# A change to a kernel

A Trainium2 kernel in raw Bass. Each change is traced through the code before it is run; then its result is given, and at the end why.

## The inputs

From the reference program:

~~~python
kernel_name = 'mk_seq_postln_d1_jaxref_r8_26aad3'
_drawn_inputs = setup_inputs
def setup_inputs(seed: int=0):
    np.random.seed(seed)
    _w = jnp.asarray
    def _L0_attn_setup():
        import jax, jax.numpy as jnp
        import numpy as np
        import math
        NUM_HEADS = 8
        D_HEAD = 128
        DEPTH = 1
        LAMBDA_INIT = 0.8 - 0.6 * math.exp(-0.3 * DEPTH)
        EPS = 1e-05
        key = jax.random.key(seed)
        ks = jax.random.split(key, 10)
        B, N, D = (2, 256, 128)
        s = 0.02
        return {'X': jax.random.normal(ks[0], (B, N, D), jnp.float32), 'Wq': jax.random.normal(ks[1], (2 * D_HEAD * NUM_HEADS, D), jnp.float32) * s, 'Wk': jax.random.normal(ks[2], (2 * D_HEAD * NUM_HEADS, D), jnp.float32) * s, 'Wv': jax.random.normal(ks[3], (2 * D_HEAD * NUM_HEADS, D), jnp.float32) * s, 'Wo': jax.random.normal(ks[4], (D, 2 * D_HEAD * NUM_HEADS), jnp.float32) * s, 'lambda_q1': jax.random.normal(ks[5], (NUM_HEADS, D_HEAD), jnp.float32) * 0.1, 'lambda_k1': jax.random.normal(ks[6], (NUM_HEADS, D_HEAD), jnp.float32) * 0.1, 'lambda_q2': jax.random.normal(ks[7], (NUM_HEADS, D_HEAD), jnp.float32) * 0.1, 'lambda_k2': jax.random.normal(ks[8], (NUM_HEADS, D_HEAD), jnp.float32) * 0.1, 'rms_scale': jnp.ones((2 * D_HEAD,), jnp.float32)}
    _L0_attn_in = _L0_attn_setup()
    def _L0_ffn_setup():
        import jax, jax.numpy as jnp
        import numpy as np
        NUM_EXPERTS = 8
        EXPERT_CAPACITY = 2.0
        key = jax.random.key(seed)
        k1, k2, k3, k4 = jax.random.split(key, 4)
        B, T, C, H, E = (4, 512, 128, 512, NUM_EXPERTS)
        x = jax.random.normal(k1, (B, T, C), jnp.float32)
        gate_w = jax.random.normal(k2, (C, E), jnp.float32) * 0.02
        w1 = jax.random.normal(k3, (E, C, H), jnp.float32) * 0.02
        w2 = jax.random.normal(k4, (E, H, C), jnp.float32) * 0.02
        return {'x': x, 'gate_w': gate_w, 'w1': w1, 'w2': w2}
    _L0_ffn_in = _L0_ffn_setup()
    _d = {'L0_attn_X': _L0_attn_in['X'], 'L0_attn_Wq': _L0_attn_in['Wq'], 'L0_attn_Wk': _L0_attn_in['Wk'], 'L0_attn_Wv': _L0_attn_in['Wv'], 'L0_attn_Wo': _L0_attn_in['Wo'], 'L0_attn_lambda_q1': _L0_attn_in['lambda_q1'], 'L0_attn_lambda_k1': _L0_attn_in['lambda_k1'], 'L0_attn_lambda_q2': _L0_attn_in['lambda_q2'], 'L0_attn_lambda_k2': _L0_attn_in['lambda_k2'], 'L0_attn_rms_scale': _L0_attn_in['rms_scale'], 'L0_ffn_gate_w': _L0_ffn_in['gate_w'], 'L0_ffn_w1': _L0_ffn_in['w1'], 'L0_ffn_w2': _L0_ffn_in['w2']}
    _x0 = _d['L0_attn_X']
    _d['L0_attn_X'] = jax.random.normal(jax.random.fold_in(jax.random.key(seed), 1), (2, 1024, 128), dtype=_x0.dtype)
    del _x0
    return _d
def setup_inputs(seed=0):
    import zlib
    import numpy as np
    out = dict(_drawn_inputs(seed))
    spreads = {'L0_attn_rms_scale': (1.0, 0.2)}
    factors = {'L0_attn_lambda_k2': 3.025, 'L0_ffn_gate_w': 5.373, 'L0_ffn_w1': 4.805, 'L0_ffn_w2': 4.739}
    for name, (base, spread) in spreads.items():
        noise = np.random.default_rng([zlib.crc32(name.encode()), seed]).standard_normal(out[name].shape)
        drawn = base * np.exp(spread * noise) if base else spread * noise
        out[name] = jnp.asarray(drawn.astype(out[name].dtype))
    for name, factor in factors.items():
        out[name] = (out[name] * factor).astype(out[name].dtype)
    return out
~~~

## The kernel

This version passes the check below. Parts that the changes do not touch are left out, as marked.

~~~python
import concourse.bass as bass
from concourse import mybir
from contextlib import ExitStack
import math
F32 = mybir.dt.float32
F32R = mybir.dt.float32r
I32 = mybir.dt.int32
BF16 = mybir.dt.bfloat16
ALU = mybir.AluOpType
ACT = mybir.ActivationFunctionType
AX = mybir.AxisListType
def need(eng, sem, value):
    if isinstance(value, int) and value <= 0:
        return
    eng.wait_ge(sem, value)
def build(nc, X, Wq, Wk, Wv, Wo, lq1, lk1, lq2, lk2, rms_scale, gate_w, w1, w2, out):
    B, N, D = X.shape
    H, DH = lq1.shape
    DV = 2 * DH
    E = gate_w.shape[1]
    F = w1.shape[2]
    P = 128
    QT = N // P
    KT = N // P
    TPH = B * QT
    GT = 4
    GPH = TPH // GT
    NC = 512
    NCH = N // NC
    PER = KT // GT
    CAP = int(2.0 * N / E)
    LAMBDA_INIT = 0.8 - 0.6 * math.exp(-0.3)
    SCALE = 1.0 / math.sqrt(DH)
    EPS = 1e-5
    WWN = DV + D
    FT = F // P
    CT = CAP // P
    NB = B * CT
    XW = D + E
    XSLOTS = 7
    SL = B * CAP
    assert CAP % P == 0 and SL == NC and FT == 4
    R = B * E
    REP = P // R
    LB = REP.bit_length() - 1
    LEVELS = 30 // LB
    LEVELS_PT = 5
    assert LEVELS * LB == 30 and LEVELS % LEVELS_PT == 0
    LAG_T = 1
    LAG_U = 6
    LAG_O = 10
    LAG_Y = 11
    AT_QB, AT_WT, AT_WP, AT_M, AT_QA = (1, 2), 4, 6, 9, (11, 13)
    AT_LN = (18, 19, 20, 21, 22)
    AT_WW = 10
    ctx = ExitStack()
    with ctx:
        def sb(name, shape, dt=F32):
            return ctx.enter_context(nc.sbuf_tensor(name, shape, dt))
        def ps(name, shape, dt=F32):
            return ctx.enter_context(nc.psum_tensor(name, shape, dt))
        def sem(name):
            return ctx.enter_context(nc.semaphore(name))
        xres = sb("xres", [P, TPH, D])
        xk_hi = sb("xk_hi", [P, TPH, D], F32R)
        xk_lo = sb("xk_lo", [P, TPH, D], F32R)
        xt_hi = sb("xt_hi", [P, B * N], F32R)
        xt_lo = sb("xt_lo", [P, B * N], F32R)
        q_hi = sb("q_hi", [P, B, 2, N], F32R)
        q_lo = sb("q_lo", [P, B, 2, N], F32R)
        prob = sb("prob", [P, 2, 2, N])
        attn = sb("attn", [P, 2, N])
        at32 = sb("at32", [P, 2, N])
        at_hi = sb("at_hi", [P, 2, KT, NC], F32R)
        at_lo = sb("at_lo", [P, 2, KT, NC], F32R)
        u_hi = sb("u_hi", [P, NC], F32R)
        u_lo = sb("u_lo", [P, NC], F32R)
        wq_s = sb("wq_s", [P, 2, D])
        wk_s = sb("wk_s", [P, 2, D])
        wv_s = sb("wv_s", [P, 2, D])
        wo_s = sb("wo_s", [P, DV])
        wot_s = sb("wot_s", [P, 2, D])
        m_hi = sb("m_hi", [P, 2, D], F32R)
        m_lo = sb("m_lo", [P, 2, D], F32R)
        wwn_hi = sb("wwn_hi", [P, WWN], F32R)
        wwn_lo = sb("wwn_lo", [P, WWN], F32R)
        ww_hi = sb("ww_hi", [P, WWN], F32R)
        ww_lo = sb("ww_lo", [P, WWN], F32R)
        rms_c = sb("rms_c", [P, 2])
        rms_raw = sb("rms_raw", [P, 2])
        ident = sb("ident", [P, P])
        ones = sb("ones", [P, P])
        neg_half = sb("neg_half", [P, TPH])
        lam_in = sb("lam_in", [H, 4, DH])
        lam_pr = sb("lam_pr", [H, 2, DH])
        lam_s = sb("lam_s", [H, 4])
        lam_d = sb("lam_d", [H, H])
        neglam = sb("neglam", [P, H])
        neglam_h = sb("neglam_h", [P, 1])
        negmax = sb("negmax", [P, 2, 2])
        psum1 = sb("psum1", [P, TPH])
        psum2 = sb("psum2", [P, 2])
        rs2 = sb("rs2", [P, 2])
        coef = sb("coef", [P, 2])
        osq = sb("osq", [P, 2, DV])
        ssq = sb("ssq", [P, 2])
        es1 = sb("es1", [P, 2])
        s1sq = sb("s1sq", [P, TPH])
        eps_c = sb("eps_c", [P, 1])
        var_o = sb("var_o", [P, 2])
        fac = sb("fac", [P, 2])
        x1 = xres
        acc_t = prob[:, 0].rearrange("p m n -> p (m n)")
        sq = attn[:, :, :].rearrange("p a n -> p (a n)").rearrange("p (t d) -> p t d", d=D)
        w_hi = at_hi[:, :, :, :].rearrange("p g k n -> p (g k n)").rearrange("p (e w f c) -> p e w f c", w=2, f=FT, c=P)
        w_lo = at_lo[:, :, :, :].rearrange("p g k n -> p (g k n)").rearrange("p (e w f c) -> p e w f c", w=2, f=FT, c=P)
        xs_hi = [xk_hi[:, n * NB:(n + 1) * NB, :].rearrange("p t d -> p (t d)") for n in range(2)]
        xs_lo = [xk_lo[:, n * NB:(n + 1) * NB, :].rearrange("p t d -> p (t d)") for n in range(2)]
        gelu = attn[:, :, :].rearrange("p a (c n) -> p (a c) n", n=SL)
        g_hi = [q_hi[:, n].rearrange("p m (c n) -> p (m c) n", n=SL) for n in range(2)]
        g_lo = [q_lo[:, n].rearrange("p m (c n) -> p (m c) n", n=SL) for n in range(2)]
        yt = osq[:, :, :].rearrange("p a n -> p (a n)")
        xg = prob[:, :, :, :].rearrange("p a m n -> p (a m n)")[:, 0:XSLOTS * NB * XW].rearrange(
            "p (s k c) -> p s k c", k=NB, c=XW)
        yr = [at32[:, n, 0:SL].rearrange("p (k d) -> p k d", d=D) for n in range(2)]
        late = sb("late", [P, 2 * N])
        late_b = late[:, :].bitcast(BF16)
        bd = late_b[:, 0:R * P].rearrange("p (e b t) -> p e b t", b=B, t=P)
        sgn = late_b[:, R * P:2 * R * P].rearrange("p (s r t) -> p s r t", s=2, t=P)
        pick = sb("pick", [P, CAP], BF16)
        slot_row = sb("slot_row", [P, CAP])
        slot_neg = sb("slot_neg", [P, CT])
        slot_row_i = sb("slot_row_i", [P, CAP], I32)
        slot_col_i = sb("slot_col_i", [P, CT], I32)
        tok_j = sb("tok_j", [P, 1], I32)
        tok_b = sb("tok_b", [P, 1], I32)
        tok_0 = sb("tok_0", [P, 1])
        tok_rows = sb("tok_rows", [P, E, B], BF16)
        idx = sb("idx", [P, CT, R], I32)
        red = sb("red", [P, NB, E])
        gelu_first = sb("gelu_first", [P, 1])
        gate_s = sb("gate_s", [D, E])
        stat = sb("stat", [P, 4, TPH])
        ln_eps = sb("ln_eps", [P, TPH])
        pr = sb("pr", [P, QT, R])
        pst = sb("pst", [P, 3, TPH])
        pr_rep = prob[:, 1, 0, :]
        rows = prob[:, 1, 1, :]
        tie = attn[:, 1, :]
        vals, gt, eq, ec, keep, sel, lc = (attn[:, 0, n * P:(n + 1) * P] for n in range(7))
        cumg = sb("cumg", [P, P], BF16)
        begun = slot_row_i[:, :].bitcast(F32)
        grp = sb("grp", [P, P])
        tri = sb("tri", [P, P])
        base = sb("base", [P, 1], I32)
        base_j = sb("base_j", [P, 1], I32)
        cand = sb("cand", [P, 1], I32)
        jcur = sb("jcur", [P, 1], I32)
        step = sb("step", [P, 1], I32)
        pw = sb("pw", [P, 1])
        cnt = sb("cnt", [P, 1])
        hit = sb("hit", [P, 1])
        n_gt = sb("n_gt", [P, 1])
        n_eq = sb("n_eq", [P, 1])
        n_sel = sb("n_sel", [P, 1])
        lim = sb("lim", [P, 1])
        off = sb("off", [P, 1])
        end = sb("end", [P, 1])
        w_dram = nc.dram_tensor("w_dram", (R, N), F32).ap()
        xg_dram = nc.dram_tensor("xg_dram", (B * N, XW), F32).ap()
        acc_dram = nc.dram_tensor("acc_dram", (B * N, D), F32).ap()
        ring = [ps("ring_a", [P, N]), ps("ring_b", [P, N])]
        t_ps = ps("t_ps", [P, N])
        u_ps = ps("u_ps", [P, NC])
        o_ps = ps("o_ps", [P, NC])
        x1t_ps = [t_ps, ring[1]]
        xs_ps = [u_ps, o_ps]
        x_in = [sem(f"x_in{b}") for b in range(B)]
        qk_in, vo_in, lam_in_s, rms_in = sem("qk_in"), sem("vo_in"), sem("lam_in_s"), sem("rms_in")
        const_ready = sem("const_ready")
        xt_ready, xt_hi_done, xt_split = sem("xt_ready"), sem("xt_hi_done"), sem("xt_split")
        xk_hi_done, xk_split = sem("xk_hi_done"), sem("xk_split")
        lam_prod, lam_sum, lam_exp, lam_diag, lam_ps = (
            sem("lam_prod"), sem("lam_sum"), sem("lam_exp"), sem("lam_diag"), sem("lam_ps"))
        lam_ready, lam_head, rms_ready = sem("lam_ready"), sem("lam_head"), sem("rms_ready")
        m_ready, m_hi_done, m_split = sem("m_ready"), sem("m_hi_done"), sem("m_split")
        q_ready, q_hi_done, q_split = sem("q_ready"), sem("q_hi_done"), sem("q_split")
        wt_ready, wt_hi_done, wt_split = sem("wt_ready"), sem("wt_hi_done"), sem("wt_split")
        wp_ready, wp_hi_done, wp_split, ww_installed = (
            sem("wp_ready"), sem("wp_hi_done"), sem("wp_split"), sem("ww_installed"))
        scores_ready, negmax_ready, prob_ready = sem("scores_ready"), sem("negmax_ready"), sem("prob_ready")
        rs2_ready, coef_ready, attn_ready = sem("rs2_ready"), sem("coef_ready"), sem("attn_ready")
        t_ready, t_copied, at_hi_done, at_split = sem("t_ready"), sem("t_copied"), sem("at_hi_done"), sem("at_split")
        u_ready, u_hi_done, u_split = sem("u_ready"), sem("u_hi_done"), sem("u_split")
        s1sq_ready, s1sq_last, last_hi_done = sem("s1sq_ready"), sem("s1sq_last"), sem("last_hi_done")
        o_ready, ssq_ready, es1_ready, var_ready, fac_ready, y_added = (
            sem("o_ready"), sem("ssq_ready"), sem("es1_ready"), sem("var_ready"), sem("fac_ready"), sem("y_added"))
        out_done = sem("out_done")
        eps_ready, ln_sum, ln_mean, ln_cent, ln_sq, ln_ssq, ln_var, ln_fac, ln_done = (
            sem("eps_ready"), sem("ln_sum"), sem("ln_mean"), sem("ln_cent"), sem("ln_sq"), sem("ln_ssq"),
            sem("ln_var"), sem("ln_fac"), sem("ln_done"))
        gate_in, x1t_ready, x1t_copied = sem("gate_in"), sem("x1t_ready"), sem("x1t_copied")
        gate_ready, gate_step, gate_exp, rows_ready, rows_copied = (
            sem("gate_ready"), sem("gate_step"), sem("gate_exp"),
            sem("rows_ready"), sem("rows_copied"))
        topk_const, const_step, cand_ready, cnt_ready, hit_ready, votes_ready, step_ready = (
            sem("topk_const"), sem("const_step"), sem("cand_ready"), sem("cnt_ready"), sem("hit_ready"),
            sem("votes_ready"), sem("step_ready"))
        next_ready, tie_step, w_stored, vals_in = sem("next_ready"), sem("tie_step"), sem("w_stored"), sem("vals_in")
        lim_ready, off_ready, pick_ready, bd_ready, tok_ready = (
            sem("lim_ready"), sem("off_ready"), sem("pick_ready"), sem("bd_ready"), sem("tok_ready"))
        cum_ready, sgn_ready, red_ready, idx_ready = (
            sem("cum_ready"), sem("sgn_ready"), sem("red_ready"), sem("idx_ready"))
        xg_stored, pn_stored, acc_stored, scattered = (
            sem("xg_stored"), sem("pn_stored"), sem("acc_stored"), sem("scattered"))
        w_in = [sem(f"w_in{n}") for n in range(2)]
        xg_in = [sem(f"xg_in{e}") for e in range(E)]
        x2_in = [sem(f"x2_in{b}") for b in range(B)]
        w_hi_done, w_split = sem("w_hi_done"), sem("w_split")
        xs_ready, xs_hi_done, xs_split, up_ready, gelu_ready = (
            sem("xs_ready"), sem("xs_hi_done"), sem("xs_split"), sem("up_ready"), sem("gelu_ready"))
        g_hi_done, g_split, down_ready, yt_copied, y_ready, y_scaled = (
            sem("g_hi_done"), sem("g_split"), sem("down_ready"), sem("yt_copied"), sem("y_ready"), sem("y_scaled"))
        ticked = sem("ticked")
        def q_index(h, which, m):
            return 4 * h + (2 if which == "b" else 0) + m
        def o_bank(r, last):
            if not last or r < TPH - LAG_O:
                return o_ps[:, :]
            return ring[r % 4 // 2][:, (r % 2) * NC:(r % 2 + 1) * NC]
        def up_bank(f):
            return ring[f // 2][:, (f % 2) * SL:(f % 2 + 1) * SL]
        def raw_of(e):
            return at32[:, e % 2, :].rearrange("p (w f c) -> p w f c", w=2, f=FT)
        def exists(h, r, first):
            return not (first and r < 0)
        block = ctx.enter_context(nc.Block())
        def heads(eng, slot):
            for i in range(TPH):
                slot(0, i, True, False, False)
            with eng.Fori(1, H - 1) as h:
                for i in range(TPH):
                    slot(h, i, False, False, False)
            for i in range(TPH):
                slot(H - 1, i, False, True, False)
            for i in range(TPH, TPH + LAG_Y):
                slot(H - 1, i, False, True, True)
        @block.sync
        def _(sp):
            for b in range(B):
                sp.dma_start(xres[:, b * QT:(b + 1) * QT, :],
                             X[b].rearrange("(t p) d -> p t d", p=P)).then_inc(x_in[b], 16)
            wq_v = Wq.rearrange("(h m e) d -> h e m d", m=2, e=P)
            wk_v = Wk.rearrange("(h m e) d -> h e m d", m=2, e=P)
            wv_v = Wv.rearrange("(h m e) d -> h e m d", m=2, e=P)
            wo_v = Wo.rearrange("d (h e) -> h d e", e=DV)
            def load_qk(h):
                sp.dma_start(wq_s[:, :, :], wq_v[bass.ds(h, 1)].rearrange("a e m d -> (a e) m d")).then_inc(qk_in, 16)
                sp.dma_start(wk_s[:, :, :], wk_v[bass.ds(h, 1)].rearrange("a e m d -> (a e) m d")).then_inc(qk_in, 16)
            def load_vo(h):
                sp.dma_start(wv_s[:, :, :], wv_v[bass.ds(h, 1)].rearrange("a e m d -> (a e) m d")).then_inc(vo_in, 16)
                sp.dma_start(wo_s[:, :], wo_v[bass.ds(h, 1)].rearrange("a d e -> (a d) e")).then_inc(vo_in, 16)
            load_qk(0)
            load_vo(0)
            for n, v in enumerate((lq1, lk1, lq2, lk2)):
                sp.dma_start(lam_in[:, n, :], v).then_inc(lam_in_s, 16)
            with nc.allow_non_contiguous_dma(reason="256 numbers, once"):
                sp.dma_start(rms_raw[:, :], rms_scale.rearrange("(m e) -> e m", e=P)).then_inc(rms_in, 16)
            with sp.Fori(1, H) as h:
                sp.wait_ge(m_ready, h)
                load_qk(h)
                sp.wait_ge(wp_ready, h)
                load_vo(h)
            sp.dma_start(gate_s[:, :], gate_w).then_inc(gate_in, 16)
            w1_v = w1.rearrange("e c (f m) -> e c f m", m=P)
            w2_v = w2.rearrange("e (f p) c -> e p f c", p=P)
            def load_w(e):
                if e > 1:
                    sp.wait_ge(w_split, 2 * (e - 1))
                sp.dma_start(raw_of(e)[:, 0], w1_v[e]).then_inc(w_in[e % 2], 16)
                sp.dma_start(raw_of(e)[:, 1], w2_v[e]).then_inc(w_in[e % 2], 16)
            def store_x1(b):
                sp.wait_ge(ln_done, b + 1)
                s = slice(b * QT, (b + 1) * QT)
                sp.dma_start(xg_dram[b * N:(b + 1) * N, 0:D].rearrange("(t p) d -> p t d", p=P),
                             x1[:, s, :]).then_inc(xg_stored, 16)
                sp.dma_start(acc_dram[b * N:(b + 1) * N, :].rearrange("(t p) d -> p t d", p=P),
                             x1[:, s, :]).then_inc(acc_stored, 16)
            sp.wait_ge(at_split, H * TPH)
            load_w(0)
            load_w(1)
            store_x1(0)
            load_w(2)
            store_x1(1)
            load_w(3)
            load_w(4)
            sp.wait_ge(gate_step, 5)
            with nc.allow_non_contiguous_dma(reason="8 numbers a token, once"):
                for b in range(B):
                    sp.dma_start(xg_dram[b * N:(b + 1) * N, D:XW].rearrange("(t p) e -> p t e", p=P),
                                 pr[:, :, b * E:(b + 1) * E]).then_inc(pn_stored, 16)
            sp.wait_ge(rows_copied, 2)
            sp.dma_start(w_dram, rows[0:P:REP, :]).then_inc(w_stored, 16)
            load_w(5)
            sp.wait_ge(w_stored, 16)
            sp.dma_start(vals, w_dram.rearrange("r (j t) -> (r j) t", t=P)).then_inc(vals_in, 16)
            load_w(6)
            load_w(7)
            sp.wait_ge(scattered, 16 * NB * E)
            for b in range(B):
                sp.dma_start(x1[:, b * QT:(b + 1) * QT, :],
                             acc_dram[b * N:(b + 1) * N, :].rearrange("(t p) d -> p t d", p=P)).then_inc(x2_in[b], 16)
            for b in range(B):
                sp.wait_ge(ln_done, B + b + 1)
                sp.dma_start(out[b].rearrange("(t p) d -> p t d", p=P),
                             x1[:, b * QT:(b + 1) * QT, :]).then_inc(out_done, 16)
            sp.wait_ge(out_done, 16 * B)
        @block.gpsimd
        def _(pool):
            pool.memset(ident[:, :], 0.0).then_inc(const_ready, 1)
            pool.memset(ones[:, :], 1.0).then_inc(const_ready, 1)
            pool.memset(neg_half[:, :], -0.5).then_inc(const_ready, 1)
            pool.memset(eps_c[:, :], EPS * DV).then_inc(const_ready, 1)
            pool.wait_ge(const_ready, 4)
            pool.affine_select(out=ident[:, :], in_=ident[:, :], compare_op=ALU.not_equal, fill=1.0, base=0,
                               pattern=[[-1, P]], channel_multiplier=1).then_inc(const_ready, 1)
            pool.memset(ln_eps[:, :], EPS * D).then_inc(eps_ready, 1)
            pool.wait_ge(eps_ready, 1)
            def ln_factors(n):
                c = slice((n % B) * QT, (n % B + 1) * QT)
                pool.wait_ge(ln_ssq, n + 1)
                pool.tensor_tensor(stat[:, 1, c], stat[:, 1, c], ln_eps[:, c], ALU.add).then_inc(ln_var, 1)
                pool.wait_ge(ln_var, n + 1)
                pool.tensor_tensor(stat[:, 2, c], stat[:, 1, c], neg_half[:, c], ALU.pow).then_inc(ln_fac, 1)
            pool.iota(jcur[:, :], pattern=[[0, 1]], base=0, channel_multiplier=1).then_inc(topk_const, 1)
            pool.iota(slot_row_i[:, :], pattern=[[1, CAP]], base=0, channel_multiplier=0).then_inc(topk_const, 1)
            pool.iota(slot_col_i[:, :], pattern=[[P, CT]], base=0, channel_multiplier=1).then_inc(topk_const, 1)
            pool.memset(grp[:, :], 1.0).then_inc(topk_const, 1)
            pool.memset(base[:, :], 0).then_inc(topk_const, 1)
            pool.memset(pw[:, :], float(2 ** (LB * (LEVELS - 1)))).then_inc(topk_const, 1)
            by_group = grp[:, :].rearrange("p (g j) -> p g j", j=REP)
            pool.wait_ge(topk_const, 6)
            pool.affine_select(out=by_group, in_=by_group, compare_op=ALU.is_ge, fill=0.0, base=0,
                               pattern=[[-REP, R], [0, REP]], channel_multiplier=1).then_inc(topk_const, 1)
            pool.wait_ge(topk_const, 7)
            pool.affine_select(out=by_group, in_=by_group, compare_op=ALU.is_ge, fill=0.0, base=REP - 1,
                               pattern=[[REP, R], [0, REP]], channel_multiplier=-1).then_inc(topk_const, 1)
            pool.wait_ge(topk_const, 8)
            pool.affine_select(out=tri[:, :], in_=grp[:, :], compare_op=ALU.is_gt, fill=0.0, base=0,
                               pattern=[[1, P]], channel_multiplier=-1).then_inc(topk_const, 1)
            for b in range(B):
                pool.wait_ge(xk_hi_done, b + 1)
                s = slice(b * QT, (b + 1) * QT)
                pool.tensor_tensor(xk_lo[:, s, :], xres[:, s, :], xk_hi[:, s, :].bitcast(F32),
                                   ALU.subtract).then_inc(xk_split, 1)
            def slot(h, i, first, last, tail):
                t = TPH * h + i
                r = i - LAG_T
                if exists(h, r, first) and r < (TPH - 1 if last else TPH):
                    tt, par, g = t - LAG_T, r % 2, (r // GT) % 2
                    need(pool, t_copied, tt + 1)
                    gabs = GPH * h + r // GT
                    if not (first and r // GT < 2):
                        pool.wait_ge(u_ready, gabs - 1)
                    s1 = psum1[:, r % TPH:r % TPH + 1]
                    pool.tensor_tensor(s1sq[:, r % TPH:r % TPH + 1], s1, s1, ALU.mult).then_inc(s1sq_ready, 1)
                    c = slice((r % GT) * P, (r % GT + 1) * P)
                    src = at32[:, par, :].rearrange("p (k q) -> p k q", q=P)
                    pool.tensor_scalar(at_hi[:, g, :, c], src, 1.0, 0.0, ALU.mult, ALU.add).then_inc(at_hi_done, 1)
                r = i - LAG_O
                if exists(h, r, first) and r < TPH:
                    tt, par = t - LAG_O, r % 2
                    if last and r == TPH - 1:
                        pool.wait_ge(s1sq_last, 1)
                    else:
                        pool.wait_ge(s1sq_ready, tt + 1)
                    need(pool, var_ready, tt - 1)
                    pool.tensor_tensor(es1[:, par:par + 1], s1sq[:, r % TPH:r % TPH + 1], eps_c[:, 0:1],
                                       ALU.mult).then_inc(es1_ready, 1)
                    pool.wait_ge(es1_ready, tt + 1)
                    pool.wait_ge(ssq_ready, tt + 1)
                    pool.tensor_tensor(var_o[:, par:par + 1], ssq[:, par:par + 1], es1[:, par:par + 1],
                                       ALU.add).then_inc(var_ready, 1)
                    need(pool, y_added, tt - 1)
                    pool.wait_ge(var_ready, tt + 1)
                    pool.tensor_tensor(fac[:, par:par + 1], var_o[:, par:par + 1], neg_half[:, 0:1],
                                       ALU.pow).then_inc(fac_ready, 1)
                r = i - LAG_T
                if exists(h, r, first) and r < (TPH - 1 if last else TPH):
                    tt = t - LAG_T
                    pool.wait_ge(at_hi_done, tt + 1)
                    pool.tensor_tensor(at_lo[:, g, :, c], src, at_hi[:, g, :, c].bitcast(F32),
                                       ALU.subtract).then_inc(at_split, 1)
                if tail and i == AT_LN[3]:
                    ln_factors(0)
            heads(pool, slot)
            def w_lower(e):
                for w in range(2):
                    pool.wait_ge(w_hi_done, 2 * e + w + 1)
                    pool.tensor_tensor(w_lo[:, e, w], raw_of(e)[:, w], w_hi[:, e, w].bitcast(F32),
                                       ALU.subtract).then_inc(w_split, 1)
            w_lower(0)
            for n in range(1, B):
                ln_factors(n)
            for e in range(1, E):
                w_lower(e)
            def where(e, k):
                c = e * B + k // CT
                return bass.IndirectOffsetOnAxis(ap=idx[:, k % CT, c:c + 1], axis=0)
            def gather(e):
                pool.wait_ge(idx_ready, 2 if e < E // 2 else 4)
                if e >= XSLOTS:
                    pool.wait_ge(xs_ready, e - XSLOTS + 1)
                    pool.wait_ge(y_scaled, e - XSLOTS + 1)
                for k in range(NB):
                    pool.indirect_dma_start(out=xg[:, e % XSLOTS, k, :], out_offset=None, in_=xg_dram,
                                            in_offset=where(e, k), bounds_check=B * N - 1).then_inc(xg_in[e], 16)
            def scatter(e):
                pool.wait_ge(y_scaled, e + 1)
                if e > 0:
                    pool.wait_ge(scattered, 16 * NB * e)
                for k in range(NB):
                    pool.indirect_dma_start(out=acc_dram, out_offset=where(e, k), in_=yr[e % 2][:, k, :], in_offset=None,
                                            bounds_check=B * N - 1, compute_op=ALU.add).then_inc(scattered, 16)
            pool.wait_ge(xg_stored, 16 * B)
            pool.wait_ge(pn_stored, 16 * B)
            pool.wait_ge(acc_stored, 16 * B)
            for e in range(XSLOTS):
                gather(e)
            scatter(0)
            for e in range(XSLOTS, E):
                gather(e)
            for e in range(1, E):
                scatter(e)
            for n in range(B, 2 * B):
                ln_factors(n)
        @block.scalar
        def _(act):
            for b in range(B):
                act.wait_ge(xt_ready, b + 1)
                act.activation(xt_hi[:, b * N:(b + 1) * N], ring[b][:, :], ACT.Copy).then_inc(xt_hi_done, 1)
            def q_round(h, which, maps=(0, 1)):
                for m in maps:
                    b = 1 if which == "b" else 0
                    for c in range(NCH):
                        cols = slice(c * NC, (c + 1) * NC)
                        act.wait_ge(q_ready, NCH * q_index(h, which, m) + c + 1)
                        act.activation(q_hi[:, b, m, cols], ring[m][:, cols], ACT.Copy).then_inc(q_hi_done, 1)
            def ln_squares(n):
                b = n % B
                act.wait_ge(ln_cent, n + 1)
                act.activation(sq[:, b * QT:(b + 1) * QT, :], x1[:, b * QT:(b + 1) * QT, :],
                               ACT.Square).then_inc(ln_sq, 1)
            q_round(0, "a")
            act.wait_ge(lam_sum, 2)
            act.activation(lam_s[:, 2:4], lam_s[:, 0:2], ACT.Exp).then_inc(lam_exp, 1)
            def slot(h, i, first, last, tail):
                t = TPH * h + i
                def q_rounds(m):
                    if not tail and i == AT_QB[m]:
                        q_round(h, "b", (m,))
                    if not last and i == AT_QA[m]:
                        q_round(h + 1, "a", (m,))
                r = i - LAG_O
                if r % GT == 0 and exists(h, r, first) and r < TPH:
                    g = GPH * h + r // GT
                    need(act, u_ready, g + 1)
                    need(act, o_ready, GT * g)
                    act.activation(u_hi[:, :], u_ps[:, :], ACT.Copy).then_inc(u_hi_done, 1)
                if not tail and i == AT_WW:
                    act.wait_ge(wp_split, h + 1)
                    act.wait_ge(wt_split, 3 * (h + 1))
                    need(act, o_ready, t - AT_WW)
                    act.activation(ww_hi[:, :], wwn_hi[:, :].bitcast(F32), ACT.Copy).then_inc(ww_installed, 1)
                    act.activation(ww_lo[:, :], wwn_lo[:, :].bitcast(F32), ACT.Copy).then_inc(ww_installed, 1)
                if not tail:
                    par = i % 2
                    for m in range(2):
                        need(act, negmax_ready, 2 * t + m + 1)
                        need(act, attn_ready, t - 1)
                        if m == 0:
                            need(act, s1sq_ready, t - TPH + 1)
                        sums = psum1[:, i:i + 1] if m == 0 else psum2[:, par:par + 1]
                        act.activation(prob[:, par, m, :], ring[m][:, :], ACT.Exp, bias=negmax[:, par, m:m + 1],
                                       accum_out=sums).then_inc(prob_ready, 1)
                q_rounds(0)
                r = i - LAG_T
                if exists(h, r, first) and r < TPH:
                    tt = t - LAG_T
                    act.wait_ge(t_ready, tt + 1)
                    need(act, at_split, tt - 1)
                    act.activation(at32[:, r % 2, :], t_ps[:, :], ACT.Copy).then_inc(t_copied, 1)
                q_rounds(1)
                r = i - LAG_O
                if exists(h, r, first) and r < TPH:
                    tt, par = t - LAG_O, r % 2
                    act.wait_ge(o_ready, tt + 1)
                    need(act, var_ready, tt - 1)
                    need(act, ssq_ready, tt - 1)
                    act.activation(osq[:, par, :], o_bank(r, last)[:, 0:DV], ACT.Square,
                                   accum_out=ssq[:, par:par + 1]).then_inc(ssq_ready, 1)
                if tail and i == AT_LN[1]:
                    ln_squares(0)
            heads(act, slot)
            def w_round(e):
                for w in range(2):
                    if w == 0:
                        act.wait_ge(w_in[e % 2], 32 * (e // 2 + 1))
                    act.activation(w_hi[:, e, w], raw_of(e)[:, w], ACT.Copy).then_inc(w_hi_done, 1)
            act.wait_ge(x1t_ready, 1)
            act.activation(acc_t[:, 0:N], x1t_ps[0][:, :], ACT.Copy).then_inc(x1t_copied, 1)
            w_round(0)
            ln_squares(1)
            w_round(1)
            w_round(2)
            act.wait_ge(x1t_ready, 2)
            act.activation(acc_t[:, N:2 * N], x1t_ps[1][:, :], ACT.Copy).then_inc(x1t_copied, 1)
            w_round(3)
            act.wait_ge(gate_step, 2)
            act.activation(pr[:, :, :], pr[:, :, :], ACT.Exp).then_inc(gate_exp, 1)
            act.activation(gelu_first[:, :], eps_c[:, :], ACT.Gelu).then_inc(ticked, 1)
            act.wait_ge(rows_ready, 1)
            act.activation(rows[:, NC:N], t_ps[:, NC:N], ACT.Copy).then_inc(rows_copied, 1)
            for e in range(4, E):
                w_round(e)
            for n in range(NB):
                h = n % CT
                act.wait_ge(cum_ready, n + 1)
                need(act, red_ready, n - 1)
                act.activation(sgn[:, n % 2], ring[h][:, :].rearrange("p (r t) -> p r t", t=P), ACT.Sign,
                               bias=slot_neg[:, h:h + 1]).then_inc(sgn_ready, 1)
            def xs_round(e):
                act.wait_ge(xs_ready, e + 1)
                need(act, up_ready, FT * (e - 1))
                act.activation(xs_hi[e % 2], xs_ps[e % 2][:, :], ACT.Copy).then_inc(xs_hi_done, 1)
            xs_round(0)
            for e in range(E + 1):
                if e < E:
                    for f in range(FT):
                        act.wait_ge(up_ready, FT * e + f + 1)
                        need(act, g_split, FT * (e - 1) + f + 1)
                        act.activation(gelu[:, f, :], up_bank(f), ACT.Gelu).then_inc(gelu_ready, 1)
                if e + 1 < E:
                    xs_round(e + 1)
                if e > 0:
                    act.wait_ge(down_ready, e)
                    need(act, y_ready, e - 1)
                    act.activation(yt, t_ps[:, 0:SL], ACT.Copy).then_inc(yt_copied, 1)
            for n in range(B, 2 * B):
                ln_squares(n)
        @block.vector
        def _(dve):
            dve.wait_ge(topk_const, 8)
            dve.tensor_copy(slot_row[:, :], slot_row_i[:, :]).then_inc(const_step, 1)
            dve.tensor_scalar(slot_neg[:, :], slot_col_i[:, :], -1.0, -0.5, ALU.mult, ALU.add).then_inc(const_step, 1)
            dve.tensor_scalar(tok_j[:, :], jcur[:, :], QT - 1, 7, ALU.bitwise_and,
                              ALU.logical_shift_left).then_inc(const_step, 1)
            dve.tensor_scalar(tok_b[:, :], jcur[:, :], 64, 4, ALU.bitwise_and,
                              ALU.logical_shift_left).then_inc(const_step, 1)
            dve.wait_ge(const_step, 4)
            dve.tensor_tensor(tok_0[:, :], tok_j[:, :], tok_b[:, :], ALU.add).then_inc(const_step, 1)
            dve.tensor_scalar(jcur[:, :], jcur[:, :], REP - 1, LB * (LEVELS - 1), ALU.bitwise_and,
                              ALU.logical_shift_left).then_inc(next_ready, 1)
            dve.wait_ge(const_step, 5)
            dve.tensor_scalar(tok_0[:, :], tok_0[:, :], P / 2.0, None, ALU.add).then_inc(const_step, 1)
            own = grp[:, :].rearrange("p (b e j) -> p e b j", b=B, e=E)[:, :, :, 0]
            dve.wait_ge(const_step, 6)
            dve.tensor_scalar(tok_rows[:, :, :], own, tok_0[:, :], None, ALU.mult).then_inc(const_step, 1)
            for b in range(B):
                dve.wait_ge(x_in[b], 16)
                s = slice(b * QT, (b + 1) * QT)
                dve.tensor_copy(xk_hi[:, s, :], xres[:, s, :]).then_inc(xk_hi_done, 1)
            for b in range(B):
                c = slice(b * N, (b + 1) * N)
                dve.wait_ge(xt_hi_done, b + 1)
                dve.tensor_tensor(xt_lo[:, c], ring[b][:, :], xt_hi[:, c].bitcast(F32),
                                  ALU.subtract).then_inc(xt_split, 1)
            def m_parts(h):
                dve.wait_ge(m_ready, h + 1)
                src = ring[0][:, 0:2 * D].rearrange("p (m d) -> p m d", m=2)
                dve.tensor_scalar(m_hi[:, :, :], src, SCALE, None, ALU.mult).then_inc(m_hi_done, 1)
                dve.wait_ge(m_hi_done, h + 1)
                dve.scalar_tensor_tensor(out=m_lo[:, :, :], in0=src, scalar=SCALE, in1=m_hi[:, :, :].bitcast(F32),
                                         op0=ALU.mult, op1=ALU.subtract).then_inc(m_split, 1)
            def q_parts(h, which, maps=(0, 1)):
                for m in maps:
                    b = 1 if which == "b" else 0
                    for c in range(NCH):
                        cols = slice(c * NC, (c + 1) * NC)
                        dve.wait_ge(q_hi_done, NCH * q_index(h, which, m) + c + 1)
                        dve.tensor_tensor(q_lo[:, b, m, cols], ring[m][:, cols], q_hi[:, b, m, cols].bitcast(F32),
                                          ALU.subtract).then_inc(q_split, 1)
            def layer_norm(n):
                b = n % B
                s = slice(b * QT, (b + 1) * QT)
                rows_n = x1[:, s, :]
                src = rows_n
                def wide(a):
                    return a.unsqueeze(2).broadcast_to([P, QT, D])
                dve.reduce_sum(stat[:, 0, s], src, AX.X).then_inc(ln_sum, 1)
                dve.wait_ge(ln_sum, n + 1)
                dve.tensor_scalar(stat[:, 3, s], stat[:, 0, s], 1.0 / D, None, ALU.mult).then_inc(ln_mean, 1)
                dve.wait_ge(ln_mean, n + 1)
                dve.tensor_tensor(rows_n, src, wide(stat[:, 3, s]), ALU.subtract).then_inc(ln_cent, 1)
            def layer_norm_sums(n):
                s = slice((n % B) * QT, (n % B + 1) * QT)
                dve.wait_ge(ln_sq, n + 1)
                dve.reduce_sum(stat[:, 1, s], sq[:, s, :], AX.X).then_inc(ln_ssq, 1)
            def layer_norm_end(n):
                s = slice((n % B) * QT, (n % B + 1) * QT)
                dve.wait_ge(ln_fac, n + 1)
                dve.scalar_tensor_tensor(out=x1[:, s, :], in0=x1[:, s, :], scalar=math.sqrt(D),
                                         in1=stat[:, 2, s].unsqueeze(2).broadcast_to([P, QT, D]),
                                         op0=ALU.mult, op1=ALU.mult).then_inc(ln_done, 1)
            m_parts(0)
            q_parts(0, "a")
            dve.wait_ge(lam_in_s, 64)
            for n in range(2):
                dve.tensor_tensor(lam_pr[:, n, :], lam_in[:, 2 * n, :], lam_in[:, 2 * n + 1, :],
                                  ALU.mult).then_inc(lam_prod, 1)
            for n in range(2):
                dve.wait_ge(lam_prod, n + 1)
                dve.reduce_sum(lam_s[:, n:n + 1], lam_pr[:, n, :], AX.X).then_inc(lam_sum, 1)
            dve.wait_ge(lam_exp, 1)
            dve.tensor_tensor(lam_s[:, 0:1], lam_s[:, 3:4], lam_s[:, 2:3], ALU.subtract).then_inc(lam_sum, 1)
            dve.wait_ge(lam_sum, 3)
            dve.tensor_scalar(lam_s[:, 1:2], lam_s[:, 0:1], -LAMBDA_INIT, None, ALU.add).then_inc(lam_sum, 1)
            dve.wait_ge(lam_sum, 4)
            dve.wait_ge(const_ready, 5)
            dve.tensor_scalar(lam_d[:, :], ident[0:H, 0:H], lam_s[:, 1:2], None, ALU.mult).then_inc(lam_diag, 1)
# ... lines 631 to 633 left out
                def head_lambda():
                    need(dve, coef_ready, t)
                    dve.tensor_copy(neglam_h[:, :], neglam[:, bass.ds(h, 1)]).then_inc(lam_head, 1)
                if i == 0 and not first:
                    head_lambda()
                def row_max(m):
                    dve.wait_ge(scores_ready, 2 * t + m + 1)
                    need(dve, prob_ready, 2 * (t - 2) + m + 1)
                    dve.tensor_reduce(negmax[:, par, m:m + 1], ring[m][:, :], axis=AX.X, op=ALU.max,
                                      negate=True).then_inc(negmax_ready, 1)
# ... lines 644 to 669 left out
                def q_lower(m):
                    if not tail and i == AT_QB[m]:
                        q_parts(h, "b", (m,))
                    if not last and i == AT_QA[m]:
                        q_parts(h + 1, "a", (m,))
# ... lines 675 to 732 left out
            def over_e(a):
                return a.unsqueeze(2).broadcast_to([P, TPH, E])
# ... lines 735 to 813 left out
            def xs_lower(e):
                dve.wait_ge(xs_hi_done, e + 1)
                dve.tensor_tensor(xs_lo[e % 2], xs_ps[e % 2][:, :], xs_hi[e % 2].bitcast(F32),
                                  ALU.subtract).then_inc(xs_split, 1)
            xs_lower(0)
            for e in range(E + 2):
# ... lines 820 to 830 left out
                if e > 1:
# ... lines 832 to 836 left out
                    dve.tensor_tensor(yr[y % 2], t_ps[:, SL:2 * SL].rearrange("p (k d) -> p k d", d=D),
                                      xg[:, y % XSLOTS, :, D + y:D + y + 1].broadcast_to([P, NB, D]),
                                      ALU.mult).then_inc(y_scaled, 1)
            for n in range(B, 2 * B):
# ... lines 841 to 847 left out
        def _(pe):
# ... lines 849 to 854 left out
            def three(dst, a_hi, a_lo, b_hi, b_lo, start=True, stop=True):
                pe.matmul(dst, a_hi, b_hi, start=start, stop=False)
                pe.matmul(dst, a_hi, b_lo, start=False, stop=False)
                return pe.matmul(dst, a_lo, b_hi, start=False, stop=stop)
            def m_product(h):
                pe.wait_ge(qk_in, 32 * (h + 1))
                for m in range(2):
                    last_m = pe.matmul(ring[0][:, m * D:(m + 1) * D], wq_s[:, m, :], wk_s[:, m, :],
                                       start=True, stop=True)
                last_m.then_inc(m_ready, 1)
            def q_product(h, which, maps=(0, 1)):
                b = 1 if which == "b" else 0
                for m in maps:
                    for c in range(NCH):
                        cols = slice(b * N + c * NC, b * N + (c + 1) * NC)
                        three(ring[m][:, c * NC:(c + 1) * NC], m_hi[:, m, :], m_lo[:, m, :],
                              xt_hi[:, cols], xt_lo[:, cols]).then_inc(q_ready, 1)
# ... lines 872 to 915 left out
                def times_x(k0, k1, r=r):
                    b, gb = (r % TPH) // QT, (r // GT) % 2
                    for k in range((r % GT) * PER + k0, (r % GT) * PER + k1):
                        last_u = three(u_ps[:, :], xk_hi[:, b * KT + k, :], xk_lo[:, b * KT + k, :],
                                       at_hi[:, gb, k, :], at_lo[:, gb, k, :],
                                       start=(k == 0), stop=(k == KT - 1))
                    return last_u
# ... lines 923 to 1024 left out
            def rows_in(e):
                pe.wait_ge(xg_in[e], 16 * NB)
                if e == 1:
                    pe.wait_ge(idx_ready, NB)
                need(pe, xs_split, e - 1)
                for k in range(NB):
                    last_x = pe.transpose(xs_ps[e % 2][:, k * P:(k + 1) * P], xg[:, e % XSLOTS, k, 0:D], ident[:, :])
                last_x.then_inc(xs_ready, 1)
            def up(e):
                pe.wait_ge(xs_split, e + 1)
                pe.wait_ge(w_split, 2 * (e + 1))
                if e == 0:
                    pe.wait_ge(sgn_ready, NB)
                for f in range(FT):
                    need(pe, gelu_ready, FT * (e - 1) + f + 1)
                    three(up_bank(f), w_hi[:, e, 0, f, :], w_lo[:, e, 0, f, :],
                          xs_hi[e % 2], xs_lo[e % 2]).then_inc(up_ready, 1)
            def down(e):
                need(pe, yt_copied, e)
                if e == 0:
                    pe.wait_ge(idx_ready, NB)
                for f in range(FT):
                    pe.wait_ge(g_split, FT * e + f + 1)
                    last_d = three(t_ps[:, 0:SL], w_hi[:, e, 1, f, :], w_lo[:, e, 1, f, :],
                                   g_hi[e % 2][:, f, :], g_lo[e % 2][:, f, :], start=(f == 0), stop=(f == FT - 1))
                last_d.then_inc(down_ready, 1)
            def rows_out(e):
                pe.wait_ge(yt_copied, e + 1)
                need(pe, y_scaled, e)
                for k in range(NB):
                    last_t = pe.transpose(t_ps[:, SL + k * P:SL + (k + 1) * P], yt[:, k * P:(k + 1) * P], ident[:, :])
                last_t.then_inc(y_ready, 1)
# ... lines 1057 to 1066 left out
_INS = ["L0_attn_X", "L0_attn_Wq", "L0_attn_Wk", "L0_attn_Wv", "L0_attn_Wo", "L0_attn_lambda_q1",
        "L0_attn_lambda_k1", "L0_attn_lambda_q2", "L0_attn_lambda_k2", "L0_attn_rms_scale",
        "L0_ffn_gate_w", "L0_ffn_w1", "L0_ffn_w2"]
def kernel(**inputs):
# ... lines 1071 to 1075 left out
    for name in _INS:
        a = np.ascontiguousarray(inputs[name])
        arrays[f"in_{name}"] = a
        args.append(nc.dram_tensor(f"in_{name}", a.shape, mybir.dt.from_np(a.dtype), kind="ExternalInput").ap())
    shape = inputs["L0_attn_X"].shape
    out = nc.dram_tensor("out_x", shape, F32, kind="ExternalOutput").ap()
# ... lines 1082 to 1085 left out
~~~

## The check

Each version is built for the chip and then run in the instruction-level simulator with its race detector on. The run must end, and the outputs must be finite and agree with the reference within bounds. A version can fail by a data race, a semaphore race, a deadlock, NaN or inf, wrong values, a read of memory that it has not written, or a refusal by the build. The simulator fills memory that was never written with NaN and refuses most reads of bytes that still belong to an earlier tile.

## Change 1, to the kernel above

~~~diff
--- before.py
+++ after.py
@@ -38,6 +38,7 @@
     NB = B * CT
     XW = D + E
     XSLOTS = 7
+    AHEAD = 4
     SL = B * CAP
     assert CAP % P == 0 and SL == NC and FT == 4
     R = B * E
@@ -425,13 +426,12 @@
             pool.wait_ge(xg_stored, 16 * B)
             pool.wait_ge(pn_stored, 16 * B)
             pool.wait_ge(acc_stored, 16 * B)
-            for e in range(XSLOTS):
+            for e in range(AHEAD):
                 gather(e)
-            scatter(0)
-            for e in range(XSLOTS, E):
-                gather(e)
-            for e in range(1, E):
+            for e in range(E):
                 scatter(e)
+                if e + AHEAD < E:
+                    gather(e + AHEAD)
             for n in range(B, 2 * B):
                 ln_factors(n)
         @block.scalar
~~~

### Trace

1. Hunks.
   - Constants: adds `AHEAD = 4`, a Python integer beside `XSLOTS = 7`. It allocates no bytes.
   - gpsimd tail: it reorders `gather(e)` and `scatter(e)`. These touch `xg` slots in `prob`, `idx`, `yr` in `at32`, `xg_dram`, `acc_dram`, and the semaphores `xg_in[e]`, `scattered`, `y_scaled`, `xs_ready`, `idx_ready`. Neither body changes.

2. Unrolled with E = 8. Before: G0..G6, S0, G7, S1..S7. After: G0 G1 G2 G3, S0 G4, S1 G5, S2 G6, S3 G7, S4 S5 S6 S7. The guard `e + AHEAD < E` holds for e = 0..3, so gathers 4..7 each appear once. All eight gathers and eight scatters remain. With NB = B*CT = 2*2 = 4, `scattered` still ends at 16*4*8 = 512, the value sync waits for.

3. Are slots reused too early? Slots are `e % XSLOTS`: experts 0..6 take 0..6 and expert 7 takes slot 0. G7 still runs `pool.wait_ge(xs_ready, 1)` and `pool.wait_ge(y_scaled, 1)`, covering PE's transpose and DVE's weight column for expert 0. It also now follows S3, which waits `y_scaled >= 4`. Ordering there is stronger than before.

4. Does a later gather land on live `prob` bytes? A slot is NB*XW = 4*136 = 544 floats: slot 3 spans 1632..2175, slot 4 2176..2719, slot 6 3264..3807, under the 4096 of `prob`. G0..G3 keep their place and their `idx_ready` wait of 2. G4..G6 move later and still wait for 4. A later write over `pr_rep` and `rows` has at least its former predecessors.

5. Can a gather and a scatter now in flight together conflict? Gathers read `xg_dram` and write `xg`; scatters read `yr` and accumulate into `acc_dram`. Both only read `idx`. The skill page on DMA warns that an accumulate beside another access to the same bytes loses writes. Scatters stay serial through `pool.wait_ge(scattered, 16 * NB * e)`: 64 for S1, 192 for S3, 448 for S7. No gather touches `acc_dram`.

6. Semaphores: each `xg_in[e]` receives only its own four increments of 16 and is awaited at 64. `scattered` has one expert in flight at each pool wait, so partial counts cannot mix. `y_scaled` comes from DVE alone.

7. Is there a cycle, since G4 now sits behind S0? S0 needs `y_scaled >= 1`. DVE has `for e in range(E + 2)` and `if e > 1`, which points to y = e - 2 (lines 832 to 836 left out); expert 0 is then scaled in trip 2. ACT runs `xs_round(e + 1)` before the `yt` copy of e - 1, so `yt` of expert 0 needs `xs_round(2)`, hence G2. By DVE trip 2 the furthest rounding expected is `xs_lower(3)`, needing G3. G0..G3 are issued before S0.

8. Middle trip: DVE trip 5 would need expert 6, hence G6. G6 follows S2, which needs `y_scaled >= 3`, produced in trip 4. Last: trip 6 needs G7, behind S3, needing `y_scaled >= 4` from trip 5. In general, trip e needs gather e + 1, behind scatter e - 3, needing a scaling from trip e - 1. The dependence points backwards, with no spare trip.

9. ACT trip 3 asks for `xs_round(4)`, hence G4, before copying `yt` of expert 2. S0's data is that of expert 0, whose `yt` was copied in ACT trip 1; by step 7 its scaling also comes behind `xs_lower(3)`, which needs G3 but not G4. For `yr` reuse, y = 2 needs S0 complete and y = 3 needs S1; each is issued once `y_scaled` is 1 and 2 respectively.

10. The PE order of `rows_in`, `up`, `down` and `rows_out` is in left-out lines 1057 to 1066. A `rows_in(4)` placed ahead of `rows_out(0)` would block; `need(pe, xs_split, e - 1)` and the two `xs_ps` banks suit a lead of one or two experts. No printed line shows such an order.

11. Do `raw_of` and `yr` still stay apart in `at32`? All `w_lower(e)` calls precede G0 on pool, ahead of every call that this change moves. The last `w_split` waits on completed reads by ACT, and DVE's wait that keeps its first write of `yr` behind pool's subtractions is in left-out lines 832 to 836. That relation is untouched.

12. Forecast: the riskiest new arrangement is G4 behind S0's wait for `y_scaled >= 1`. It closes because `for e in range(AHEAD)` supplies experts 0..3, the most the printed ACT and DVE loops appear to require. A hang through the unseen PE order is the remaining risk; passing is expected.

Verdict before the run: it passes the check (chance of passing: 90 in 100).

### Result

The version passed the check. It also gave the right result on a Trainium2 chip.

## Why change 1 passed

A near version deadlocked:

~~~text
DeadlockException: Deadlock detected!
simulate(): machine quiescent with 6 timeline(s) still parked — deadlock:
  Core 0: DVE waits for ACT, ACT waits for PE, PE waits for PL, PL waits for DVE.
  The program has branches, so an instruction said to be still to come may never run.
  Core 0: DVE is stuck at I-3711 (TensorTensor, kernel.py:816): xs_hi_done (Sem212) is 3 and must be >= 4. ACT I-2256 (Activation, kernel.py:535) would add 1, but comes 1 instruction after I-2255, where ACT is stuck; 4 more instructions would add to it.
[cut]
~~~

From that version to this one:

~~~diff
--- before.py
+++ after.py
@@ -39,5 +39,5 @@
     XW = D + E
     XSLOTS = 7
-    AHEAD = 3
+    AHEAD = 4
     SL = B * CAP
     assert CAP % P == 0 and SL == NC and FT == 4
~~~

The tight point is the lead of the gathers over the scatters on pool's in-order queue. In DVE trip e the rounding remainder of expert e + 1 comes before the scaling of expert e - 2; the message supports this order, though part of the loop is left out. With `AHEAD = 4`, that trip's gather sits behind `scatter(e - 3)`. Its `pool.wait_ge(y_scaled, e + 1)` then asks for e - 2 scalings, and trip e - 1 has already made them. For trip 2, `for e in range(AHEAD)` has issued gather 3 before any scatter.

With `AHEAD = 3`, gather 3 follows `scatter(0)`, which waits for `y_scaled` >= 1. DVE gives that only in trip 2, after `xs_lower(3)`. The message shows DVE I-3711 with `xs_hi_done` at 3, needing 4. ACT is stuck at I-2255, one instruction before the rounding that would add 1. The rest of the ring reads: ACT waits for PE (likely `xs_ready`), PE for PL (likely `xg_in[3]`), PL for DVE (likely `y_scaled`). The rule comes from the code's waits and queue order, and the message confirms it.

The trace in hindsight. The forecast was right. Steps 7 and 8 decided it. The counts hold: trip 5 needs gather 6 behind scatter 2 with `y_scaled` 3, and trip 6 needs gather 7 behind scatter 3 with 4. "with no spare trip" is borne out by the deadlock at 3.

Step 9 is false in "each is issued once `y_scaled` is 1 and 2 respectively": scatter 1 also waits for `scattered` >= 64, and it follows gather 4 with its `idx_ready` >= 4.

Step 7 inferred the DVE order from left-out lines, and the message supports it. Step 10 rested on the left-out PE order; the pass settles its doubt about `rows_in(4)` ahead of `rows_out(0)`. Step 9's reuse of `yr` also leans on unprinted waits.

To carry over. When producer and consumer DMAs are interleaved on one in-order queue, find the furthest item that the other engines take in before they release the first result. The initial lead must cover that item, and the same count must hold in a middle trip and the last.
